# A change to a kernel

A Trainium2 kernel in raw Bass. Each change is traced through the code before it is run; then its result is given, and at the end why.

## The inputs

The reference program's inputs, by name, type and shape:

~~~text
L0_attn_u: float32 [4, 256, 256]
L0_attn_W_in: float32 [256, 1288]
L0_attn_conv_w: float32 [4, 768]
L0_attn_conv_b: float32 [768]
L0_attn_dt_bias: float32 [8]
L0_attn_A_log: float32 [8]
L0_attn_D: float32 [8]
L0_attn_norm_scale: float32 [512]
L0_attn_W_out: float32 [512, 256]
L0_ffn_wg: float32 [8, 256]
L0_ffn_w1: float32 [8, 256, 352]
L0_ffn_w2: float32 [8, 176, 256]
~~~

## The kernel

This version passes the check below. Parts that the changes do not touch are left out, as marked.

~~~python
from contextlib import ExitStack
import numpy as np
import concourse.bass as bass
from concourse import mybir
F32 = mybir.dt.float32
F32R = mybir.dt.float32r
BF16 = mybir.dt.bfloat16
I32 = mybir.dt.int32
U32 = mybir.dt.uint32
ALU = mybir.AluOpType
ACT = mybir.ActivationFunctionType
AX = mybir.AxisListType
P = 128
# ... lines 14 to 22 left out
class Chain:
    def __init__(self, sem):
        self.sem, self.n = sem, 0
    def add(self, ins):
        ins.then_inc(self.sem, 1)
        self.n += 1
def build(nc, u_in, w_in, conv_w, conv_b, dt_bias, a_log, d_skip, norm_scale, w_out, wg_t, w1, w2, out):
    T, D = u_in.shape
    NT = T // P
    KD = D // P
    E, _, FF = w1.shape
    F = FF // 2
    FH = F // 2
    DI = w_out.shape[0]
    KI = DI // P
    NHEADS = a_log.shape[1]
    HD = DI // NHEADS
    CONVD = conv_w.shape[1]
    NC = CONVD // P
    TAPS = conv_w.shape[2]
    NPROJ = w_in.shape[1]
    SEQ = 2 * P
    NH = T // 512
    UNITS = 2 * NT + E - 1
    TK = 2 * NT
    EG = 2
    NWG = E // EG
    NW2 = 2
    NWP = NWG - 1
# ... lines 52 to 59 stand in the diff
    with ctx:
        def sb(name, shape, dt=F32):
            return ctx.enter_context(nc.sbuf_tensor(name, shape, dt))
        def sem(name):
            return ctx.enter_context(nc.semaphore(name))
        W1F, W2F = E * KD * FF, E * 2 * D
        x_sb = sb("x_sb", [P, NT, D])
        w1h = sb("w1h", [P, W1F], F32R)
        w2h = sb("w2h", [FH, W2F], F32R)
        with nc.sbuf_tensor("segl", [P, 2, NHEADS, P], F32R) as segl:
            pass
        winh = sb("winh", [P, KD, NPROJ], F32R)
        wouth = sb("wouth", [P, KI, D], F32R)
        def landing(name, shape):
            with nc.sbuf_tensor(name + "s", shape, F32) as raw:
                pass
            return raw, sb(name + "l", shape, F32R)
        w1s, w1l = landing("w1", [P, W1F])
        w2s, w2l = landing("w2", [FH, W2F])
        with nc.sbuf_tensor("xn_late", [P, NT, D], F32) as xn_late:
# ... lines 80 to 83 left out
        tri = sb("tri", [P, P])
        after = sb("after", [P, P], F32R)
# ... lines 86 to 116 left out
        cwt = sb("cwt", [P, NC, TAPS])
        cbt = sb("cbt", [P, NC])
# ... lines 119 to 125 left out
        with nc.sbuf_tensor("xn", [P, NT, D], F32) as xn:
            pass
        segh = sb("segh", [P, 2, NHEADS, P], F32R)
        with ExitStack() as ffn:
            def fb(name, shape, dt=F32):
                return ffn.enter_context(nc.sbuf_tensor(name, shape, dt))
# ... lines 132 to 157 left out
        conv = sb("conv", [P, NC, T])
        sz = sb("sz", [P, NT, DI])
        with nc.sbuf_tensor("xTh", [P, NT, KD, P], F32R) as xTh, nc.sbuf_tensor("xTl", [P, NT, KD, P], F32R) as xTl:
# ... lines 161 to 175 left out
        dal = sb("dal", [P, NT, NHEADS])
# ... lines 177 to 180 left out
        with nc.sbuf_tensor("dt_rows", [NHEADS, T], F32) as dt_rows:
# ... lines 182 to 187 left out
        with nc.sbuf_tensor("tap2", [P, 2, 512], F32) as tap2:
# ... lines 189 to 194 left out
        bank = [ctx.enter_context(nc.psum_tensor(f"bank{i}", [P, 512], F32)) for i in range(8)]
        ps_turn = [bank[0], bank[1], bank[2]]
        GT = NT // 2
        ps_log = [bank[3 + i][:, 0:GT * E].rearrange("p (t e) -> p t e", t=GT) for i in range(2)]
        ps_rank = bank[6][:, 0:NT * E].rearrange("p (t e) -> p t e", t=NT)
        ps_cnt = bank[7][:, 0:E]
        ps_tab = bank[5][:, 0:3 * UNITS]
        ps_xt = [bank[0][:, 0:D], bank[1][:, 0:D]]
        ps_h = [bank[2][:, 0:FF], bank[3][:, 0:FF]]
        ps_y = [bank[4][:, 0:D], bank[5][:, 0:D]]
        ps_gt = [bank[6][0:FH, 0:2 * P], bank[7][0:FH, 0:2 * P]]
        ps_proj = [bank[3], bank[4]]
        ps_z = [bank[5], bank[6]]
        TH = NT * NHEADS
        ps_dtrow = [bank[7][0:NHEADS, :], bank[2][0:NHEADS, :]]
        ps_dt, ps_cum, ps_end = (bank[7][:, i * TH:(i + 1) * TH] for i in range(3))
        ps_xtok = bank[0]
        ps_btok, ps_cb = bank[1][:, 0:P], bank[1][:, P:2 * P]
        ps_seg = [bank[2], bank[3]]
        ps_ydiag = bank[4]
        ps_yt = bank[5]
        ps_state = ps_yoff = bank[6]
        ps_o = bank[7][:, 0:D]
# ... lines 218 to 272 left out
        shift_ready = sem("shift_ready")
        out_stored = sem("out_stored")
        proj_psum = sem("proj_psum")
        tap_ready = sem("tap_ready")
        conv_sum = sem("conv_sum")
        conv_full = sem("conv_full")
# ... lines 279 to 294 left out
        seg_low_first = sem("seg_low_first")
# ... lines 296 to 324 left out
        def _(sp):
# ... lines 326 to 339 left out
            def store_rows(q, src):
                for i in range(NT // 2):
                    sp.wait_ge(xn_ready, NT * q + 2 * i + 2)
                    dst = xn_dram[2 * i * P:2 * (i + 1) * P, :].rearrange("(t p) d -> p t d", p=P)
                    sp.dma_start(dst, src[:, 2 * i:2 * i + 2, :]).then_inc(xn_stored, 16)
# ... lines 345 to 354 left out
            sp.dma_start(cwt[:, :, :], conv_w.rearrange("a n k -> (a n) k").rearrange("(c p) k -> p c k", p=P))\
# ... lines 356 to 358 left out
            for dst, src in ((dtb, dt_bias), (alog, a_log), (dsk, d_skip)):
                sp.dma_start(dst[:, :], src.broadcast_to([P, NHEADS])).then_inc(ld_small, 16)
# ... lines 361 to 370 left out
        def _(pool):
            own = Chain(pool_own)
            def select(dst, fill, compare, pattern, base, mult):
                pool.affine_select(out=dst, in_=dst, compare_op=compare, fill=fill, base=base,
                                   pattern=pattern, channel_multiplier=mult).then_inc(consts, 1)
            pool.memset(mhalf[:, :], -0.5).then_inc(consts, 1)
            own.add(pool.memset(ident[:, :], 0.0))
            own.add(pool.memset(tri[:, :], 1.0))
# ... lines 379 to 385 left out
            select(tri[:, :], 0.0, ALU.is_ge, [[1, P]], 0, -1)
# ... lines 387 to 436 left out
            def seg_input(t):
# ... lines 438 to 442 left out
                pool.tensor_tensor(segh[:, t % 2, :, :], tri[:, :].unsqueeze(1).broadcast_to([P, NHEADS, P]),
                                   dah[:, t, :].bitcast(F32).unsqueeze(2).broadcast_to([P, NHEADS, P]), ALU.mult)\
                    .then_inc(seg_in, 1)
            def skip_input(t):
                pool.wait_ge(xs_ready, t + 1)
                if t >= 1:
                    pool.wait_ge(yd_used, t)
                pool.tensor_tensor(xd[:, :].rearrange("p (h d) -> p h d", h=NHEADS),
                                   xs[:, :].rearrange("p (h d) -> p h d", h=NHEADS),
                                   dsk[:, :].unsqueeze(2).broadcast_to([P, NHEADS, HD]), ALU.mult)\
                    .then_inc(xd_ready, 1)
            def state_input(t):
                pool.wait_ge(xdt_ready, t + 1)
                if t == 0:
                    pool.wait_ge(cum_exp, 2)
                if t >= 2:
                    pool.wait_ge(state_psum, t // 2)
                pool.tensor_tensor(xde[:, :].rearrange("p (h d) -> p h d", h=NHEADS),
                                   xdt[:, t % 2, :].rearrange("p (h d) -> p h d", h=NHEADS),
                                   eend[:, t, :].unsqueeze(2).broadcast_to([P, NHEADS, HD]), ALU.mult)\
                    .then_inc(xde_ready, 1)
            def add_tap(n):
# ... lines 465 to 471 stand in the diff
                pool.tensor_tensor(x_sb[:, t, :], x_sb[:, t, :], yin[:, 0, t, :], ALU.add).then_inc(x_part, 1)
            def y_deviation(t):
                pool.wait_ge(vy_ready, t + 1)
                pool.tensor_tensor(ry[:, t:t + 1], vy[:, t:t + 1], mhalf[:, 0:1], ALU.pow)\
                    .then_inc(ry_ready, 1)
            pool.wait_ge(consts, N_CONST)
            for i in range(NT // 2):
                deviation(0, i)
            for i in range(NWG - NWP, NWG):
                low_part(w1l, w1s, w1h, slice(i * SEG1, (i + 1) * SEG1), i + 1)
            lanes_of_slots(0)
            moe(0)
            for i in range(NT // 2 + 1):
                if 1 <= i < NT // 2:
                    add_first(0, 2 * i)
                    add_first(0, 2 * i + 1)
# ... lines 488 to 494 stand in the diff
                if i < NT:
                    if i % 2 == 0:
                        state_input(i)
                    if i + 2 < NT:
                        seg_input(i + 2)
                if i < NT:
                    skip_input(i)
                if 2 <= i < NT + 2:
                    y_deviation(i - 2)
                if i >= 4 and i % 2 == 0:
# ... lines 505 to 511 stand in the diff
            def turned(q, i):
                act.wait_ge(xt_psum, NT // 2 * q + i + 1)
                dst = (xTh if q == 1 else xT)[:, 2 * i:2 * i + 2, :, :].rearrange("p t k n -> p (t k n)")
                act.activation(dst, ps_turn[i % 3][:, :], ACT.Copy).then_inc(xt_ready, 1)
            def gate(f, i):
                act.wait_ge(gate_in, 2 * f + i + 1)
                at = slice(i * GT, (i + 1) * GT)
                act.activation(ge[:, at, :], gl[:, at, :], ACT.Exp).then_inc(gate_exp, 1)
            def slot_values(f):
                act.wait_ge(units_ready, f + 1)
                act.activation(tab[:, 0, :, :], unit_oh[:, :, :], ACT.Copy, scale=prow[:, 0:1])\
                   .then_inc(tab_rows, 1)
                for c in range(2):
                    at = slice(c * NT, (c + 1) * NT)
                    act.activation(tab[:, 2, at, :], unit_oh[:, at, :], ACT.Copy, scale=float(c * T) - BIG)\
                       .then_inc(tab_rows, 1)
            def high_part(dst, src, ready=None, count=16):
                if ready is not None:
                    act.wait_ge(ready, count)
                act.activation(dst, src, ACT.Copy).then_inc(w_hi, 1)
            def unit_x(f, s):
# ... lines 533 to 536 left out
                act.activation(uxh[:, u % 2, :, :].rearrange("p k n -> p (k n)"), ps_xt[u % 2], ACT.Copy)\
# ... lines 538 to 544 left out
            def unit_g(f, s):
# ... lines 546 to 549 left out
                act.activation(gth[:, u % 2, :, :].rearrange("p k n -> p (k n)"), ps_gt[u % 2], ACT.Copy)\
# ... lines 551 to 574 left out
            turned(0, 0)
            turned(0, 1)
            high_part(*early[0])
            high_part(*early[1])
            turned(0, 2)
            turned(0, 3)
            gate(0, 0)
            high_part(*early[2])
            gate(0, 1)
            for e in early[3:5]:
                high_part(*e)
            slot_values(0)
            for e in early[5:]:
                high_part(*e)
            moe(0)
            def scale_first(f, t):
                if t == 2:
                    act.wait_ge(cw_ready, 2 * (f + 1))
                act.wait_ge(y_back[t // 2], 32 * (f + 1))
                act.activation(yin[:, 0, t, :], yin[:, 0, t, :], ACT.Copy, scale=cw[:, 0, t:t + 1])\
                   .then_inc(y_scaled, 1)
            def normalise(i):
                act.wait_ge(shift_ready, i + 1)
                for t in (2 * i, 2 * i + 1):
                    act.activation(xn[:, t, :], x_sb[:, t, :], ACT.Identity, bias=shift[:, t:t + 1],
# ... lines 600 to 622 stand in the diff
                act.wait_ge(z_psum, t + 1)
                act.activation(sz[:, t, :], ps_z[t % 2][:, :], ACT.Silu).then_inc(z_ready, 1)
            def copy_tokens(t):
                act.wait_ge(xtok_psum, t + 1)
                if t >= 1:
                    act.wait_ge(xd_ready, t)
                act.activation(xs[:, :], ps_xtok[:, :], ACT.Copy).then_inc(xs_ready, 1)
                if t % 2 == 0:
                    act.wait_ge(cb_psum, t + 1)
                    if t >= 2:
                        act.wait_ge(state_psum, t // 2)
                    act.activation(btok[:, :], ps_btok, ACT.Copy).then_inc(btok_ready, 1)
            def decays(t):
                hh = NHEADS // 2
                for i in range(2):
                    act.wait_ge(seg_psum, 2 * t + i + 1)
                    if t >= 1:
                        act.wait_ge(mm_ready, t)
                    act.activation(dec[:, i * hh:(i + 1) * hh, :].rearrange("p h l -> p (h l)"),
                                   ps_seg[i][:, :], ACT.Exp).then_inc(dec_ready, 1)
            def copy_state(t):
# ... lines 644 to 646 left out
                act.activation(state[:, :], ps_state[:, :], ACT.Copy).then_inc(state_ready, 1)
            def squares(t):
                act.wait_ge(yg_ready, t + 1)
                if t >= 1:
                    act.wait_ge(ssq_ready, t)
                act.activation(ysq[:, :], yg[:, t % 2, :], ACT.Square, accum_out=ssq[:, t:t + 1])\
                    .then_inc(ssq_ready, 1)
            def seg_low(t):
                act.wait_ge(seg_psum, 2 * (t - 1))
                for h in range(NHEADS):
                    last = act.activation(segl[:, t % 2, h, :], tri[:, :], ACT.Copy, scale=dal[:, t, h:h + 1])
                last.then_inc(seg_low_in, 1)
            def y_high(t):
                act.wait_ge(yt_psum, t + 1)
                if t >= 1:
                    act.wait_ge(o_psum, t)
                act.activation(yth[:, :, :].rearrange("p k n -> p (k n)"), ps_yt[:, :], ACT.Copy)\
                    .then_inc(yth_ready, 1)
            for n in range(NC * NH + 2):
                if n < NC * NH:
                    tap(n)
                if n == NC * NH + 1:
# ... lines 669 to 676 stand in the diff
                    act.activation(aexp[:, :], alog[:, :], ACT.Exp).then_inc(a_exp, 1)
            for i in range(NT + 3):
                if i < NT:
                    if i >= 1:
                        copy_tokens(i)
                    decays(i)
                if i == 0:
                    act.wait_ge(cum_psum, 2)
                    act.activation(ecum[:, :, :].rearrange("p t h -> p (t h)"), ps_cum, ACT.Exp).then_inc(cum_exp, 1)
                    act.activation(eend[:, :, :].rearrange("p t h -> p (t h)"), ps_end, ACT.Exp).then_inc(cum_exp, 1)
                if 2 <= i < NT + 2:
                    squares(i - 2)
                if 1 <= i < NT + 1:
                    if (i - 1) % 2 == 0:
                        copy_state(i - 1)
                if i + 2 < NT:
                    seg_low(i + 2)
                if 2 <= i < NT + 2:
                    y_high(i - 2)
                if i == NT:
                    turned(2, 0)
                    turned(2, 1)
                if i == NT + 1:
                    gate(1, 0)
            turned(2, 2)
            turned(2, 3)
# ... lines 703 to 709 stand in the diff
            def turn(q, i):
                n = NT // 2 * q
                src = xn_late if q == 2 else xn
                pe.wait_ge(xn_ready, NT * q + 2 * i + 2)
                if i >= 3:
                    pe.wait_ge(xt_ready, n + i - 2)
                    if q == 1:
                        pe.wait_ge(xtl_ready, i - 2)
                for j in range(2):
                    for k in range(KD):
                        last = pe.transpose(ps_turn[i % 3][:, (j * KD + k) * P:(j * KD + k + 1) * P],
                                            src[:, 2 * i + j, k * P:(k + 1) * P], ident[:, :])
                last.then_inc(xt_psum, 1)
            def split3(out_ap, pairs):
                n = len(pairs)
                for a in range(3):
                    for i, (lh, ll, rh, rl) in enumerate(pairs):
                        l, r = ((lh, rh), (lh, rl), (ll, rh))[a]
# ... lines 728 to 736 left out
            def keep_warm(count, free):
                for _ in range(count):
                    pe.matmul(free[:, :], ones16[:, :], ones16[:, 0:1].broadcast_to([P, 512]), start=True, stop=True)
            def route(f):
# ... lines 741 to 749 left out
                keep_warm(WARM + 2, bank[4])
# ... lines 751 to 802 left out
            def moe(f):
                keep_warm(2 * WARM - 1, bank[4])
# ... lines 805 to 827 left out
            keep_warm(WARM + 1, bank[4])
            pe.wait_ge(ld_wg, 16)
            turn(0, 0)
            keep_warm(WARM // 2, bank[4])
            turn(0, 1)
            logits(0, 0)
            logits(0, 1)
            turn(0, 2)
            turn(0, 3)
            keep_warm(WARM // 2 + 1, bank[5])
# ... lines 838 to 841 left out
            def project(n):
                h, c = divmod(n, NC)
                pe.wait_ge(xtl_ready, 2 * h + 2)
                if n >= 2:
                    pe.wait_ge(conv_sum, n - 1)
                col = DI + ORDER[c] * P
                pairs = [(winh[:, k, col:col + P], winl[:, k, col:col + P],
                          xTh[:, 4 * h:4 * h + 4, k, :], xTl[:, 4 * h:4 * h + 4, k, :]) for k in range(KD)]
                split3(ps_proj[n % 2][:, :].rearrange("p (t n) -> p t n", t=4), pairs).then_inc(proj_psum, 1)
            def project_dt(h):
                pe.wait_ge(xtl_ready, 2 * h + 2)
                pairs = [(winh[:, k, DI + CONVD:NPROJ], winl[:, k, DI + CONVD:NPROJ],
                          xTh[:, 4 * h:4 * h + 4, k, :], xTl[:, 4 * h:4 * h + 4, k, :]) for k in range(KD)]
                split3(ps_dtrow[h].rearrange("p (t n) -> p t n", t=4), pairs).then_inc(dtrow_psum, 1)
            def turn_dt():
                pe.wait_ge(dtrow_ready, 2)
                for t in range(NT):
                    last = pe.transpose(ps_dt[:, t * NHEADS:(t + 1) * NHEADS], dt_rows[:, t * P:(t + 1) * P],
                                        ident[0:NHEADS, 0:NHEADS])
                last.then_inc(dt_psum, 1)
            def project_z(t):
                if t >= 2:
                    pe.wait_ge(z_ready, t - 1)
                pairs = [(xTh[:, t, k, :], xTl[:, t, k, :], winh[:, k, 0:DI], winl[:, k, 0:DI])
                         for k in range(KD)]
# ... lines 867 to 888 stand in the diff
            pe.matmul(ps_end, after[:, :].bitcast(F32), daf, start=True, stop=True).then_inc(cum_psum, 1)
            def by_token(t):
                tok = slice(t * P, (t + 1) * P)
                pe.wait_ge(conv_ready, NC * (t // 4 + 1))
                if t >= 1:
                    pe.wait_ge(xdt_ready, t)
                for c in range(KI):
                    last = pe.transpose(ps_xtok[:, c * P:(c + 1) * P], conv[:, c, tok], ident[:, :])
                last.then_inc(xtok_psum, 1)
                if t >= 1:
                    pe.wait_ge(cbm_ready, t)
                if t % 2 == 0:
                    pe.transpose(ps_btok, conv[:, KI, tok], ident[:, :])
                pe.matmul(ps_cb, conv[:, KI, tok], conv[:, KI + 1, tok], start=True, stop=True)\
                    .then_inc(cb_psum, 1)
                pe.wait_ge(seg_in, t + 1)
                if t < 2:
                    pe.wait_ge(seg_low_first, t + 1)
# ... lines 907 to 909 left out
                for i in range(2):
                    if t >= 1:
                        pe.wait_ge(dec_ready, 2 * t - 1 + i)
                    elif i == 1:
                        pe.wait_ge(conv_sum, NC * NH)
                    for part, first in ((segh, True), (segl, False)):
# ... lines 916 to 919 left out
            def carry(t):
# ... lines 921 to 930 left out
                else:
                    pe.wait_ge(state_ready, t // 2 + 1)
                    pe.matmul(ps_yoff[:, :], conv[:, KI + 1, tok], state[:, :], start=True, stop=True)\
# ... lines 934 to 961 left out
            for i in range(NT + 3):
                if i < NT:
                    by_token(i)
                if 1 <= i < NT + 1:
                    carry(i - 1)
                    within(i - 1)
                if i == NT + 1:
                    turn_y(NT - 1)
                if i >= 3:
                    project_out(i - 3)
                if i == NT + 1:
                    logits(1, 0)
                    logits(1, 1)
                if 2 <= i < NT + 1:
                    turn_y(i - 2)
                if i == NT:
                    turn(2, 0)
                    turn(2, 1)
# ... lines 980 to 985 stand in the diff
            moe(1)
        @block.vector
        def _(dve):
            own = Chain(dve_own)
            def settle():
                dve.wait_ge(dve_own, own.n)
            def statistics(q, i):
                for t in (2 * i, 2 * i + 1):
                    own.add(dve.bn_stats(st[:, t, :], x_sb[:, t, :]))
                settle()
                for t in (2 * i, 2 * i + 1):
                    own.add(dve.bn_aggr(mv[:, t, :], st[:, t, :]))
                settle()
                dve.tensor_scalar(vare[:, 2 * i:2 * i + 2], mv[:, 2 * i:2 * i + 2, 1], EPS, None, ALU.add)\
                   .then_inc(var_ready, 1)
            def normalise(q, i):
                dst = xn_late if q == 2 else xn
                dve.wait_ge(rstd_ready, NT // 2 * q + i + 1)
                for t in (2 * i, 2 * i + 1):
                    dve.tensor_scalar(dst[:, t, :], x_sb[:, t, :], mv[:, t, 0:1], rstd[:, t:t + 1],
                                      ALU.subtract, ALU.mult).then_inc(xn_ready, 1)
            def gate(f, i):
                def over_e(a):
                    return a.unsqueeze(2).broadcast_to([P, GT, E])
# ... lines 1010 to 1022 left out
                for c in range(2):
                    own.add(dve.tensor_tensor(ohv[:, c, at, :], over_e(topi[:, at, c]),
                                              lanes[:, 0:E].unsqueeze(1).broadcast_to([P, GT, E]), ALU.is_equal))
# ... lines 1026 to 1030 left out
            def weights(f):
# ... lines 1032 to 1035 left out
                for c in range(2):
                    own.add(dve.tensor_tensor(sc[:, c, :], top[:, :, c], grec[:, :], ALU.mult))
# ... lines 1038 to 1044 left out
                for c in range(2):
                    dve.scalar_tensor_tensor(out=cw[:, c, :], in0=sc[:, c, :], scalar=0.5, in1=wrec[:, :],
                                             op0=ALU.mult, op1=ALU.mult).then_inc(cw_ready, 1)
            def route(f):
                dve.wait_ge(rank_ready, f + 1)
                own.add(dve.tensor_scalar(tr[:, :], ps_cnt, (P - 1) / 2.0, 1.0 / P, ALU.add, ALU.mult))
# ... lines 1051 to 1057 left out
                own.add(dve.scalar_tensor_tensor(out=slot[:, :, :],
                                                 in0=base[:, :].unsqueeze(1).broadcast_to([P, NT, E]),
                                                 scalar=float(P), in1=ps_rank, op0=ALU.mult, op1=ALU.add))
                settle()
                own.add(dve.tensor_tensor(osl[:, :, :].rearrange("p (c t) e -> p c (t e)", c=2),
                                          oh[:, :, :].rearrange("p (c t) e -> p c (t e)", c=2),
                                          slot[:, :, :].rearrange("p t e -> p (t e)").unsqueeze(1)
                                          .broadcast_to([P, 2, NT * E]), ALU.mult))
# ... lines 1066 to 1068 left out
                own.add(dve.tensor_scalar(hif[:, :], slk[:, :], -(P - 1) / 2.0, 1.0 / P, ALU.add, ALU.mult))
# ... lines 1070 to 1072 left out
                dve.scalar_tensor_tensor(out=lo[:, :], in0=hi[:, :], scalar=-float(P), in1=slk[:, :],
                                         op0=ALU.mult, op1=ALU.add).then_inc(lo_ready, 1)
                dve.tensor_tensor(unit_oh[:, :, :], hi[:, :].unsqueeze(2).broadcast_to([P, TK, UNITS]),
                                  lanes[:, :].unsqueeze(1).broadcast_to([P, TK, UNITS]), ALU.is_equal)\
                   .then_inc(units_ready, 1)
                dve.wait_ge(units_ready, f + 1)
                dve.tensor_tensor(tab[:, 1, :, :], unit_oh[:, :, :],
                                  tile_id[:, :].unsqueeze(2).broadcast_to([P, TK, UNITS]), ALU.mult)\
# ... lines 1081 to 1088 left out
                dve.scalar_tensor_tensor(out=gidx[:, :], in0=ps_tab[:, UNITS:2 * UNITS], scalar=float(P),
                                         in1=srow[:, :], op0=ALU.mult, op1=ALU.add).then_inc(idx_ready, 1)
# ... lines 1091 to 1095 left out
                own.add(dve.tensor_tensor(ule[:, :, :], incl[:, :].unsqueeze(1).broadcast_to([P, UNITS, E]),
                                          lanes[:, :].unsqueeze(2).broadcast_to([P, UNITS, E]), ALU.is_le))
# ... lines 1098 to 1109 left out
            def unit_gate(f, s):
# ... lines 1111 to 1114 left out
                dve.tensor_tensor(g[:, u % 2, :], ps_h[u % 2][:, F:FF], sl[:, u % 2, :], ALU.mult)\
# ... lines 1116 to 1130 left out
            def moe(f):
# ... lines 1132 to 1135 left out
                for s in range(UNITS + 2):
# ... lines 1137 to 1144 left out
                    if f == 0 and 5 <= s < 5 + 2 * KD:
                        k, part = divmod(s - 5, 2)
                        at = slice(part * NPROJ // 2, (part + 1) * NPROJ // 2)
                        dve.wait_ge(w_hi, NWG + NW2 + s - 4)
                        dve.tensor_tensor(winl[:, k, at], wins[:, k, at], winh[:, k, at].bitcast(F32),
                                          ALU.subtract).then_inc(w_lo, 1)
                    if f == 0 and s == 9:
                        dve.wait_ge(ld_wout, 16)
                        dve.wait_ge(ld_small, 16 * N_SMALL)
                        for k in range(KI):
                            dve.tensor_scalar(wouts[:, k, :], wouts[:, k, :], nsc[:, k:k + 1], None, ALU.mult)\
                               .then_inc(wout_scaled, 1)
                    if f == 0 and 11 <= s < 11 + KI:
                        k = s - 11
                        dve.wait_ge(w_hi, NWG + NW2 + 2 * KD + k + 1)
                        dve.tensor_tensor(woutl[:, k, :], wouts[:, k, :], wouth[:, k, :].bitcast(F32),
                                          ALU.subtract).then_inc(w_lo, 1)
            def combine(f, i):
# ... lines 1163 to 1177 stand in the diff
            def mean_shift(i):
                dve.wait_ge(rstd_ready, NT // 2 + i + 1)
                at = slice(2 * i, 2 * i + 2)
                dve.scalar_tensor_tensor(out=shift[:, at], in0=mv[:, at, 0], scalar=-1.0, in1=rstd[:, at],
                                         op0=ALU.mult, op1=ALU.mult).then_inc(shift_ready, 1)
            def turned_low(i):
                dve.wait_ge(xt_ready, NT // 2 + i + 1)
                dve.tensor_tensor(xTl[:, 2 * i:2 * i + 2, :, :].rearrange("p t k n -> p (t k n)"),
                                  ps_turn[i % 3][:, :],
                                  xTh[:, 2 * i:2 * i + 2, :, :].rearrange("p t k n -> p (t k n)").bitcast(F32),
                                  ALU.subtract).then_inc(xtl_ready, 1)
            def low_part(i):
                dve.wait_ge(w_hi, i + 1)
                at = slice(i * SEG1, (i + 1) * SEG1)
                dve.tensor_tensor(w1l[:, at], w1s[:, at], w1h[:, at].bitcast(F32), ALU.subtract).then_inc(w_lo, 1)
            def low_part_2(i):
                dve.wait_ge(w_hi, NWG + i + 1)
                at = slice(i * SEG2, (i + 1) * SEG2)
                dve.tensor_tensor(w2l[:, at], w2s[:, at], w2h[:, at].bitcast(F32), ALU.subtract).then_inc(w_lo, 1)
            dve.wait_ge(consts, N_CONST)
            for i in range(NT // 2 + 1):
                if i < NT // 2:
                    if i % (NT // 4) == 0:
                        dve.wait_ge(ld_x[i // (NT // 4)], 16)
                    statistics(0, i)
                if i >= 1:
                    normalise(0, i - 1)
            low_part(0)
            gate(0, 0)
            gate(0, 1)
            route(0)
            low_part_2(0)
            moe(0)
            weights(0)
            for i in range(NT // 2 + 1):
                if i < NT // 2:
                    combine(0, i)
                if i >= 1:
                    mean_shift(i - 1)
# ... lines 1217 to 1224 stand in the diff
            def dt_steps():
                made = 0
                def chained(ins):
                    nonlocal made
                    own.add(ins)
                    made = own.n
                def previous():
                    dve.wait_ge(dve_own, made)
                dve.wait_ge(dt_psum, 1)
                chained(dve.tensor_tensor(dtx[:, :, :], ps_dt.rearrange("p (t h) -> p t h", t=NT),
                                          dtb[:, :].unsqueeze(1).broadcast_to(v), ALU.add))
                yield
                previous()
                dve.scalar_tensor_tensor(out=dta[:, :, :], in0=dtx[:, :, :], scalar=-1.0, in1=dtx[:, :, :],
                                         op0=ALU.mult, op1=ALU.min).then_inc(dt_in, 1)
                yield
                yield
                yield
# ... lines 1243 to 1250 left out
                chained(dve.tensor_tensor(dts[:, :, :], dtu[:, :, :], dtp[:, :, :], ALU.mult))
                yield
                previous()
                chained(dve.tensor_tensor(dtq[:, :, :], dts[:, :, :], dts[:, :, :], ALU.mult))
                yield
                previous()
                chained(dve.tensor_scalar(dtp[:, :, :], dtq[:, :, :], ATANH[-1], None, ALU.mult))
                yield
                for coef in ATANH[-2:0:-1]:
                    previous()
                    chained(dve.scalar_tensor_tensor(out=dtp[:, :, :], in0=dtp[:, :, :], scalar=coef,
                                                     in1=dtq[:, :, :], op0=ALU.add, op1=ALU.mult))
                    yield
                previous()
                chained(dve.scalar_tensor_tensor(out=dtr[:, :, :], in0=dtp[:, :, :], scalar=1.0, in1=dts[:, :, :],
                                                 op0=ALU.add, op1=ALU.mult))
                chained(dve.tensor_scalar(dta[:, :, :], dtx[:, :, :], 0.0, None, ALU.max))
                yield
                previous()
                chained(dve.scalar_tensor_tensor(out=dtv[:, :, :], in0=dtr[:, :, :], scalar=2.0,
                                                 in1=dta[:, :, :], op0=ALU.mult, op1=ALU.add))
                yield
                previous()
                dve.wait_ge(a_exp, 1)
                dve.scalar_tensor_tensor(out=da[:, :, :], in0=dtv[:, :, :], scalar=-1.0,
                                         in1=aexp[:, :].unsqueeze(1).broadcast_to(v), op0=ALU.mult,
                                         op1=ALU.mult).then_inc(da_ready, 1)
                yield
                dve.wait_ge(da_ready, 1)
                chained(dve.tensor_copy(dah[:, :, :], da[:, :, :]))
                yield
                previous()
# ... lines 1283 to 1289 stand in the diff
                c = ORDER[c]
# ... lines 1291 to 1297 stand in the diff
                    if back < TAPS - 1:
                        own.add(ins)
                    else:
                        ins.then_inc(conv_sum, 1)
                    if n >= 3:
                        next(steps, None)
                    if n >= 5:
# ... lines 1305 to 1322 stand in the diff
                dve.wait_ge(xs_ready, t + 1)
                if t >= 2:
                    dve.wait_ge(ydiag_psum, t - 1)
                    if t % 2 == 0:
                        dve.wait_ge(xde_ready, t // 2)
                dve.tensor_tensor(heads(xdt[:, t % 2, :]), heads(ps_xtok[:, :]),
                                  dtv[:, t, :].unsqueeze(2).broadcast_to([P, NHEADS, HD]), ALU.mult)\
                   .then_inc(xdt_ready, 1)
            def mix_matrix(t):
                dve.wait_ge(cb_psum, t + 1)
                dve.wait_ge(btok_ready, t // 2 + 1)
# ... lines 1334 to 1339 stand in the diff
                                  cbm[:, t % 2, :].unsqueeze(1).broadcast_to([P, NHEADS, P]), ALU.mult)\
                   .then_inc(mm_ready, 1)
            def gated(t):
                if t % 2 == 1:
                    dve.wait_ge(yoff_psum, t // 2 + 1)
                    if t >= 3:
                        dve.wait_ge(yg_ready, t)
                    dve.tensor_tensor(heads(yf[:, :]), heads(ps_yoff[:, :]),
                                      ecum[:, t, :].unsqueeze(2).broadcast_to([P, NHEADS, HD]), ALU.mult)\
                       .then_inc(yf_ready, 1)
                dve.wait_ge(ydiag_psum, t + 1)
                dve.wait_ge(xd_ready, t + 1)
                if t >= 1:
                    dve.wait_ge(yg_ready, t)
                dve.tensor_tensor(y1[:, :], ps_ydiag[:, :], xd[:, :], ALU.add).then_inc(yd_used, 1)
                dve.wait_ge(yd_used, t + 1)
                if t % 2 == 1:
                    dve.wait_ge(yf_ready, t // 2 + 1)
# ... lines 1358 to 1362 left out
                dve.tensor_tensor(yg[:, t % 2, :], y1[:, :], sz[:, t, :], ALU.mult).then_inc(yg_ready, 1)
            def y_variance(t):
                dve.wait_ge(ssq_ready, t + 1)
                dve.tensor_scalar(vy[:, t:t + 1], ssq[:, t:t + 1], 1.0 / DI, EPS, ALU.mult, ALU.add)\
# ... lines 1367 to 1374 left out
            def add_mixed(t):
                dve.wait_ge(o_psum, t + 1)
                dve.wait_ge(ry_ready, t + 1)
                dve.scalar_tensor_tensor(out=x_sb[:, t, :], in0=ps_o, scalar=ry[:, t:t + 1],
                                         in1=x_sb[:, t, :], op0=ALU.mult, op1=ALU.add).then_inc(o_used, 1)
            for i in range(NT + 3):
# ... lines 1381 to 1394 left out
                if i >= 5 and i % 2 == 1:
                    normalise(2, (i - 5) // 2)
                if i == NT + 1:
                    gate(1, 0)
            normalise(2, NT // 2 - 1)
# ... lines 1400 to 1434 left out
~~~

## The check

Each version is built for the chip and then run in the instruction-level simulator with its race detector on. The run must end, and the outputs must be finite and agree with the reference within bounds. A version can fail by a data race, a semaphore race, a deadlock, NaN or inf, wrong values, a read of memory that it has not written, or a refusal by the build. The simulator fills memory that was never written with NaN and refuses most reads of bytes that still belong to an earlier tile.

## Change 1, to the kernel above

~~~diff
--- before.py
+++ after.py
@@ -52,8 +52,11 @@
     SEG1, SEG2 = EG * KD * FF, E // NW2 * 2 * D
     ORDER = [KI, KI + 1] + list(range(KI))
     WARM = 7
+    DVE_TAPS = (5, 8, NC * NH - 1)
     DT_AT = 4
-    Z_AT = [1, 2, 4, 5, 7, 9, 10, 11]
+    Z_AT = [1, 2, 4, 5, 7, 9, 11, 11]
+    def split_taps(n):
+        return len([m for m in range(n) if m not in DVE_TAPS])
     xn_dram = nc.dram_tensor("xn_rows", (T, D), F32, kind="Internal").ap()
     y_dram = nc.dram_tensor("y_rows", (2 * T, D), F32, kind="Internal").ap()
     ctx = ExitStack()
@@ -465,7 +468,7 @@
                 h, c = divmod(n, NC)
                 pool.wait_ge(conv_sum, n + 1)
                 dst = conv[:, ORDER[c], 512 * h:512 * (h + 1)].rearrange("p (b s) -> p b s", s=SEQ)[:, :, 1:SEQ]
-                src = tap2[:, n % 2, :].rearrange("p (b s) -> p b s", s=SEQ)[:, :, 0:SEQ - 1]
+                src = tap2[:, split_taps(n) % 2, :].rearrange("p (b s) -> p b s", s=SEQ)[:, :, 0:SEQ - 1]
                 pool.tensor_tensor(dst, dst, src, ALU.add).then_inc(conv_full, 1)
             def add_first(f, t):
                 pool.wait_ge(y_scaled, (NT - 2) * f + t - 1)
@@ -488,7 +491,8 @@
                 if i >= 1:
                     deviation(1, i - 1)
             for n in range(NC * NH):
-                add_tap(n)
+                if n not in DVE_TAPS:
+                    add_tap(n)
                 if n in (NC * NH - 3, NC * NH - 1):
                     seg_input(0 if n < NC * NH - 1 else 1)
             for i in range(NT + 3):
@@ -505,7 +509,7 @@
                     deviation(2, i // 2 - 2)
             lanes_of_slots(1)
             moe(1)
-            for t in range(2, NT):
+            for t in range(2, NT - 2):
                 add_first(1, t)
         @block.scalar
         def _(act):
@@ -600,23 +604,31 @@
                                    scale=rstd[:, t:t + 1]).then_inc(xn_ready, 1)
             for t in range(2, NT):
                 scale_first(0, t)
-            for i in range(NT // 2 + 1):
-                if i < NT // 2:
-                    normalise(i)
-                if i >= 1:
-                    turned(1, i - 1)
+            normalise(0)
+            normalise(1)
+            turned(1, 0)
+            turned(1, 1)
+            normalise(2)
+            normalise(3)
+            turned(1, 2)
             def tap(n):
                 h, c = divmod(n, NC)
                 act.wait_ge(proj_psum, n + 1)
-                act.activation(conv[:, ORDER[c], 512 * h:512 * (h + 1)], ps_proj[n % 2][:, :], ACT.Copy,
-                               scale=cwt[:, ORDER[c], TAPS - 1:TAPS])
-                if n >= 2:
-                    act.wait_ge(conv_full, n - 1)
-                act.activation(tap2[:, n % 2, :], ps_proj[n % 2][:, :], ACT.Copy,
-                               scale=cwt[:, ORDER[c], TAPS - 2:TAPS - 1]).then_inc(tap_ready, 1)
+                ins = act.activation(conv[:, ORDER[c], 512 * h:512 * (h + 1)], ps_proj[n % 2][:, :], ACT.Copy,
+                                     scale=cwt[:, ORDER[c], TAPS - 1:TAPS])
+                if n not in DVE_TAPS:
+                    k = split_taps(n)
+                    if k >= 2:
+                        act.wait_ge(conv_full, k - 1)
+                    ins = act.activation(tap2[:, k % 2, :], ps_proj[n % 2][:, :], ACT.Copy,
+                                         scale=cwt[:, ORDER[c], TAPS - 2:TAPS - 1])
+                ins.then_inc(tap_ready, 1)
             def conv_silu(n):
                 h, c = divmod(n, NC)
-                act.wait_ge(conv_full, n + 1)
+                if n in DVE_TAPS:
+                    act.wait_ge(conv_sum, n + 1)
+                else:
+                    act.wait_ge(conv_full, split_taps(n) + 1)
                 part = conv[:, ORDER[c], 512 * h:512 * (h + 1)]
                 act.activation(part, part, ACT.Silu, bias=cbt[:, ORDER[c]:ORDER[c] + 1]).then_inc(conv_ready, 1)
             def z_silu(t):
@@ -669,8 +681,9 @@
                     copy_tokens(0)
                 if n >= 2:
                     conv_silu(n - 2)
-                if n - 1 in Z_AT:
-                    z_silu(Z_AT.index(n - 1))
+                for t in range(NT):
+                    if Z_AT[t] == n - 1:
+                        z_silu(t)
                 if n == DT_AT:
                     act.wait_ge(dt_in, 1)
                     act.activation(dtu[:, :, :], dta[:, :, :], ACT.Exp).then_inc(dt_exp, 1)
@@ -703,7 +716,7 @@
             gate(1, 1)
             slot_values(1)
             moe(1)
-            for t in range(2, NT):
+            for t in range(2, NT - 2):
                 scale_first(1, t)
         @block.tensor
         def _(pe):
@@ -867,22 +880,25 @@
                 split3(ps_z[t % 2][:, :], pairs).then_inc(z_psum, 1)
             pe.wait_ge(w_hi, NWG + NW2 + 2 * KD + KI)
             pe.wait_ge(w_lo, NWG - NWP + NW2 + 2 * KD + KI)
+            pe.wait_ge(shift_ready, 1)
+            keep_warm(WARM, bank[5])
             turn(1, 0)
             turn(1, 1)
-            keep_warm(WARM, bank[5])
-            turn(1, 2)
+            keep_warm(WARM // 2, bank[5])
             project_dt(0)
             project(0)
-            turn(1, 3)
-            project(1)
-            project_dt(1)
+            turn(1, 2)
             for n in range(1, NC * NH):
-                if n >= 2:
-                    project(n)
+                project(n)
+                if n == 2:
+                    project_dt(1)
                 if n == 3:
                     turn_dt()
-                if n in Z_AT:
-                    project_z(Z_AT.index(n))
+                for t in range(NT):
+                    if Z_AT[t] == n:
+                        project_z(t)
+                if n == 1:
+                    turn(1, 3)
             pe.wait_ge(da_ready, 1)
             daf = da[:, :, :].rearrange("p t h -> p (t h)")
             pe.matmul(ps_cum, tri[:, :], daf, start=True, stop=True).then_inc(cum_psum, 1)
@@ -980,6 +996,7 @@
                     keep_warm(WARM - 1, bank[2])
             turn(2, 2)
             logits(1, 2)
+            keep_warm(WARM, bank[5])
             turn(2, 3)
             logits(1, NT // 2 - 1)
             route(1)
@@ -1163,15 +1180,16 @@
                 if i == 0:
                     dve.wait_ge(cw_ready, 2 * (f + 1))
                 dve.wait_ge(y_back[i], 32 * (f + 1))
+                own_sum = i == 0 or (f == 1 and i == NT // 2 - 1)
                 for t in (2 * i, 2 * i + 1):
-                    if i == 0:
+                    if own_sum:
                         own.add(dve.scalar_tensor_tensor(out=x_sb[:, t, :], in0=yin[:, 0, t, :],
                                                          scalar=cw[:, 0, t:t + 1], in1=x_sb[:, t, :],
                                                          op0=ALU.mult, op1=ALU.add))
-                if i == 0:
+                if own_sum:
                     settle()
                 for t in (2 * i, 2 * i + 1):
-                    if i >= 1:
+                    if not own_sum:
                         dve.wait_ge(x_part, (NT - 2) * f + t - 1)
                     dve.scalar_tensor_tensor(out=x_sb[:, t, :], in0=yin[:, 1, t, :], scalar=cw[:, 1, t:t + 1],
                                              in1=x_sb[:, t, :], op0=ALU.mult, op1=ALU.add).then_inc(x_done, 1)
@@ -1217,8 +1235,10 @@
                 if i < NT // 2:
                     dve.wait_ge(x_done, 2 * i + 2)
                     statistics(1, i)
-                if i >= 2:
-                    turned_low(i - 2)
+                if i == 2:
+                    turned_low(0)
+                    turned_low(1)
+            turned_low(2)
             v = [P, NT, NHEADS]
             def flat(a):
                 return a[:, :, :].rearrange("p t h -> p (t h)")
@@ -1283,7 +1303,6 @@
                 dve.tensor_tensor(dal[:, :, :], da[:, :, :], dah[:, :, :].bitcast(F32), ALU.subtract)\
                    .then_inc(da_split, 1)
             spans = 512 // SEQ
-            turned_low(NT // 2 - 1)
             steps = dt_steps()
             for n in range(NC * NH):
                 h, c = divmod(n, NC)
@@ -1291,7 +1310,7 @@
                 dve.wait_ge(tap_ready, n + 1)
                 src = ps_proj[n % 2][:, :].rearrange("p (b s) -> p b s", b=spans)
                 dst = conv[:, c, 512 * h:512 * (h + 1)].rearrange("p (b s) -> p b s", b=spans)
-                for back in range(2, TAPS):
+                for back in range(1 if n in DVE_TAPS else 2, TAPS):
                     ins = dve.scalar_tensor_tensor(out=dst[:, :, back:SEQ], in0=src[:, :, 0:SEQ - back],
                                                    scalar=cwt[:, c, TAPS - 1 - back:TAPS - back],
                                                    in1=dst[:, :, back:SEQ], op0=ALU.mult, op1=ALU.add)
@@ -1305,18 +1324,21 @@
                         next(steps, None)
                     if back < TAPS - 1:
                         settle()
+                if n == 0:
+                    turned_low(NT // 2 - 1)
                 if n in (1, 2):
                     dve.wait_ge(dtrow_psum, n)
                     dve.tensor_copy(dt_rows[:, 512 * (n - 1):512 * n], ps_dtrow[n - 1]).then_inc(dtrow_ready, 1)
             for _ in steps:
                 pass
+            def first_seg_low(t):
+                dve.tensor_tensor(segl[:, t, :, :], tri[:, :].unsqueeze(1).broadcast_to([P, NHEADS, P]),
+                                  dal[:, t, :].unsqueeze(2).broadcast_to([P, NHEADS, P]), ALU.mult)\
+                   .then_inc(seg_low_first, 1)
             dve.wait_ge(da_split, 1)
             dve.wait_ge(z_psum, NT)
             dve.wait_ge(proj_psum, NC * NH)
-            for t in range(2):
-                dve.tensor_tensor(segl[:, t, :, :], tri[:, :].unsqueeze(1).broadcast_to([P, NHEADS, P]),
-                                  dal[:, t, :].unsqueeze(2).broadcast_to([P, NHEADS, P]), ALU.mult)\
-                   .then_inc(seg_low_first, 1)
+            first_seg_low(0)
             def heads(a):
                 return a.rearrange("p (h d) -> p h d", h=NHEADS)
             def scale_dt(t):
@@ -1334,6 +1356,8 @@
                 if t >= 2:
                     dve.wait_ge(mm_ready, t - 1)
                 dve.tensor_tensor(cbm[:, t % 2, :], ps_cb, tri[:, :], ALU.mult).then_inc(cbm_ready, 1)
+                if t == 0:
+                    first_seg_low(1)
                 dve.wait_ge(cbm_ready, t + 1)
                 dve.wait_ge(dec_ready, 2 * t + 2)
                 dve.tensor_tensor(mm[:, t % 2, :, :], dec[:, :, :],
~~~

### Trace

1. The diff, in order.
 - Constants: `DVE_TAPS`, a new `Z_AT`, `split_taps`.
 - Pool `add_tap`: the `tap2` slot becomes `split_taps(n) % 2`; calls are skipped for `DVE_TAPS`; the last `add_first` range shrinks to `range(2, NT - 2)`.
 - ACT: the loop over `normalise`/`turned(1, ·)` is unrolled (`xn`, `xTh`, `ps_turn`, `xt_ready`); `tap` and `conv_silu` branch on `DVE_TAPS` (`tap_ready`, `conv_full`, `conv_sum`); `z_silu` loops over `t`; the `scale_first(1, ·)` range shrinks.
 - PE: a wait on `shift_ready`, moved `keep_warm`, `turn(1, 2)`, `turn(1, 3)`, `project_dt(1)`; one `keep_warm` on bank 5 before `turn(2, 3)`.
 - DVE: `combine` gets `own_sum`; the `turned_low` calls move; an extra `back == 1` step for `DVE_TAPS`; `first_seg_low(1)` moves into `mix_matrix(0)` (`segl`, `seg_low_first`).

2. Sizes. `Z_AT` has eight entries and is indexed by `t` in `range(NT)`, so NT is taken as 8. Then T = 1024 and NH = 2. `ps_xtok` is one 512-column bank filled by KI chunks of 128, so KI = 4; `ORDER` has KI + 2 = 6 entries, so NC = 6 and NC*NH = 12. `DVE_TAPS` is (5, 8, 11); the split taps are 0, 1, 2, 3, 4, 6, 7, 9, 10, nine of them.

3. Does `conv_full` still count right? Pool increments it nine times, in split order. `tap(10)` has k = 8 and waits for 7, which is the add of split index 6 (tap 7), the last one added before slot 0 is reused is index 6 and slot 8 % 2 = 0 was read by it. `conv_silu(10)` waits for 8 + 1 = 9, the total. For tap 5, `conv_silu` waits for `conv_sum` 6. `add_tap(10)` reads `tap2[:, 0]`, the slot `tap(10)` wrote. The counts agree.

4. Is the DVE tap complete? `range(1 if n in DVE_TAPS else 2, TAPS)` adds the missing term: `scalar=cwt[:, c, TAPS - 1 - back:TAPS - back]` at back = 1 is column TAPS - 2, the coefficient ACT used for `tap2`. `settle()` follows each step with `back < TAPS - 1`, and the last step increments `conv_sum`. The DVE starts after `tap_ready` n + 1, which `ins.then_inc(tap_ready, 1)` gives once per tap in both branches. Closed.

5. Z projections. PE at n = 11 issues `project_z(6)` (waits `z_ready` 5) and `project_z(7)` (waits `z_ready` 6). ACT's `z_silu(5)` runs at n = 10, because `Z_AT[5]` is 9, and needs nothing from PE's n = 11. `z_silu(6)` and `z_silu(7)` run at ACT n = 12. No cycle arises there by itself.

6. The transposes for q = 1. `turned(q, i)` holds `.then_inc(xt_ready, 1)`, one per call. The early ACT code calls `turned(0, 0)` to `turned(0, 3)`, so `xt_ready` reaches 4. The old loop ran i = 0..4 and called `turned(1, i - 1)` for i = 1..4: four calls, taking it to 8. The new text is `normalise(0)`, `normalise(1)`, `turned(1, 0)`, `turned(1, 1)`, `normalise(2)`, `normalise(3)`, `turned(1, 2)`: three calls, taking it to 7. Is `turned(1, 3)` called elsewhere?

7. Looking further down the ACT queue. After the definition of `z_silu` come `copy_tokens`, `decays`, `copy_state`, `squares`, `seg_low`, `y_high`, then `for n in range(NC * NH + 2):` with `tap`, `copy_tokens(0)`, `conv_silu`, `z_silu` and the `DT_AT` work. The only lines left out between the unrolled block and that loop are three inside `copy_state`. The hunk offsets also agree: 600 to 604 plus eight added lines gives 669 to 681. The next `turned` call on ACT is `turned(2, 0)`, in the later loop at `i == NT`. So no `turned(1, 3)` runs in the convolution phase.

8. Who needs it? `turned_low(i)` opens with `dve.wait_ge(xt_ready, NT // 2 + i + 1)`. For i = 0, 1, 2 that is 5, 6, 7, met by the three calls. For `turned_low(NT // 2 - 1)`, i = 3, it is 8. The new place is inside the tap loop: `if n == 0: turned_low(NT // 2 - 1)`. So the DVE finishes tap 0, giving `conv_sum` 1, and then waits for `xt_ready` 8 with a count of 7.

9. Can ACT reach `turned(2, 0)` and fill the count by accident? ACT does `tap(0)`, `tap(1)`, `tap(2)` with `conv_silu(0)` at n = 2. `tap(2)` has k = 2 and waits `conv_full` 1, met by `add_tap(0)` after `conv_sum` 1. At n = 3, `tap(3)` needs `proj_psum` 4. Even with that, `conv_silu(1)` needs `conv_full` 2, hence `add_tap(1)` waiting on `conv_sum` 2, hence the DVE's n = 1, which lies behind the stuck wait. ACT therefore stops before its later loop.

10. PE on the same schedule. `project_dt(0)` and `project(0)` need `xtl_ready` 2, met by `turned_low(0)` and `turned_low(1)` at DVE i = 2. `turn(1, 2)` has i = 2 and no reuse wait. At n = 1: `project(1)`, `project_z(0)`, then `turn(1, 3)`, which waits `xt_ready` 5 and `xtl_ready` 1, both met. It puts its transposes in `ps_turn[0]`, where nobody on ACT copies them. At n = 2 `project(2)` waits `conv_sum` 1, met; `project_dt(1)` then has `pe.wait_ge(xtl_ready, 2 * h + 2)` = 4, while `xtl_ready` is 3. PE stops too, so `proj_psum` stays at 3. DVE, PE and ACT all end up blocked, and Pool waits for `conv_sum` 2.

11. Could something fail earlier? Pulling `turned_low(1)` ahead of `combine(0, 3)` raises the question whether `tap(0)` writes `conv` over buffers of the closed FFN scope while `combine(0, 3)` still reads. ACT's `normalise(3)` precedes `tap(0)` and waits `shift_ready` 4, which `mean_shift(3)` gives after `combine(0, 3)` on the DVE. Closed. `keep_warm(WARM, bank[5])` follows `shift_ready` 1, after `combine(0, 0)` and its `y_back` wait; the printed lines show no reader of bank 5 left open, though the evacuation lines of the first `moe` are left out.

12. Places after the stall, briefly. `segl` lies over `winh`, and `first_seg_low(0)` follows `z_psum` NT and `proj_psum` 12; `first_seg_low(1)` comes later on the same queue, and `by_token(1)` waits `seg_low_first` 2. `own_sum` for f = 1, i = 3 adds both terms on the DVE with `settle()` between, matching the dropped Pool and ACT calls for t = 6 and 7. The `x_part` thresholds for f = 1, t = 2..5 are 7..10; phase 0 gives six and phase 1 gives four, so 10 is reached. These are sound.

13. Weighing. The missing `turned(1, 3)` leaves `xt_ready` at 7 against a wait for 8, on every schedule, and the later increments are all behind work that needs the DVE to proceed. The Trainium skill names an unsatisfiable set of semaphore waits as a usual cause of kernel hangs, and this is one. Nothing found earlier produces a race or a bad value first. The forecast is a deadlock in the convolution phase, DVE after tap 0 and PE at `project_dt(1)`.

Verdict before the run: it deadlocks (chance of passing: 2 in 100).

### Result

The version deadlocked.

~~~text
DeadlockException: Deadlock detected!
simulate(): machine quiescent with 60 timeline(s) still parked — deadlock:
  core 0 I-3157: parked on SemWait { wait: SyncWait { sync_type: semaphore, id: 126, ant_name: Some("xtl_ready"), wait_mode: sem_ge_imm, wait_value: Some(4), wait_reg: None }, receive_overhead_ns: 29 }
  core 0 I-379: parked on SemWait { wait: SyncWait { sync_type: semaphore, id: 174, ant_name: Some("conv_sum"), wait_mode: sem_ge_imm, wait_value: Some(2), wait_reg: None }, receive_overhead_ns: 35 }
~~~

## Trying a fix

Steps 6 to 10 found it. The message's `xtl_ready` 4 is PE's wait in `project_dt(1)`, and `conv_sum` 2 is Pool's wait in `add_tap(1)`; the other 58 parked timelines are not printed. The repair must restore the lost `turned(1, 3)`, after `tap(1)`, where PE's order puts its transposes.

~~~diff
--- before.py
+++ after.py
@@ -678,4 +678,6 @@
                 if n < NC * NH:
                     tap(n)
+                if n == 1:
+                    turned(1, 3)
                 if n == NC * NH + 1:
                     copy_tokens(0)
~~~

`tap(1)` needs only `proj_psum` 2, and PE reaches `turn(1, 3)` without `conv_sum`, so `xt_psum` and `xt_ready` reach 8, `turned_low(3)` raises `xtl_ready` to 4, and `turned(2, 0)` counts from 8 again. The copy now follows two taps, but `xTh` is read by projections while `conv` and `tap2` are written, so they should not overlap. Left-out allocations and the earlier `turned_low(1)` remain a modest risk. Chance of passing: 88 in 100.

The patched version passed the check.

The run confirms that the restored `turned(1, 3)` lets every wait be met; the patched version was not run on a chip. The patch cures the fault and keeps the change's order. "must restore the lost `turned(1, 3)`, after `tap(1)`" is too strong: `project(1)` and `project_z(0)` wait for no tap, so a call before `tap(0)` also ends the stall.

## Why change 1 failed

The rule comes from the code: a wait for a count above every increment that can still be reached never ends. In the passing kernel the loop to `NT // 2 + 1` protected these lines, because its last trip issued `turned(1, 3)` before any tap. A chip would be expected to hang as well, since the Trainium skill's page "Debugging Trainium Hangs" lists unsatisfiable semaphore waits as a cause.

The trace in hindsight. The forecast was right. Step 6 decided it by counting the producer's calls, and step 8 set that total against the consumer's wait. Steps 9 and 10 predicted the two parked waits that the message prints.

Step 11 left `keep_warm(WARM, bank[5])` partly open, because the evacuation lines of the first `moe` are left out. The patched version has the same line and passed, so the check finds nothing there. Step 12's places also stand in the patched version. Step 7's claim that the missing call is nowhere else before the taps agrees with the run of the patched version, which adds just that call.

To carry over. When a loop is unrolled or its calls are moved between other work, count for each wait the increments that can come without that wait being passed, and set that count against the value it waits for. A total over the whole kernel is not enough: here the calls `turned(2, 0)` to `turned(2, 3)` would take `xt_ready` past 8, but they lie behind the wait.
